# Edge-attention phase: order of the three per-group PSUM turns and copies, and the waits of the vector products on them

A Trainium2 kernel in raw Bass, reviewed for correctness before it was run.

## The reference

~~~python
import numpy as np
import jax
import jax.numpy as jnp
def _softmax(x, axis=-1):
    return jax.nn.softmax(x, axis=axis)
def _gelu(x):
    return jax.nn.gelu(x, approximate=True)
def _silu(x):
    return jax.nn.silu(x)
def _sigmoid(x):
    return jax.nn.sigmoid(x)
def _layernorm(x, axis=-1, eps=1e-05):
    m = jnp.mean(x, axis=axis, keepdims=True)
    v = jnp.var(x, axis=axis, keepdims=True)
    return (x - m) / jnp.sqrt(v + eps)
def _scatter_add(tgt, idx, src, axis=0):
    return tgt.at[idx].add(src)
def _segment_sum(src, seg, n):
    return jax.ops.segment_sum(src, seg, n)
kernel_name = 'mk_gnn_preln_d4_gnn_r8_617a9c'
def setup_inputs(seed: int=0):
    np.random.seed(seed)
    _w = jnp.asarray
    def _rec_inputs():
        import jax
        import jax.numpy as jnp
        _gk = jax.random.key(seed)
        x = -0.000202 + 1 * jax.random.normal(jax.random.fold_in(_gk, 1), (6250, 128), jnp.float32)
        src = jax.random.randint(jax.random.fold_in(_gk, 2), (100000,), 0, 6250, jnp.int32)
        dst = jnp.minimum((6250 * jax.random.uniform(jax.random.fold_in(_gk, 3), (100000,)) ** 2.0).astype(jnp.int32), 49999)
        _o = jnp.argsort(dst, stable=True)
        src = src[_o]
        dst = dst[_o]
        edge_attr_128 = -8.513e-05 + 0.999844 * jax.random.normal(jax.random.fold_in(_gk, 12), (100000, 128), jnp.float32)
        edge_weight = jax.random.uniform(jax.random.fold_in(_gk, 14), (100000,), jnp.float32, 0.0, 1)
        edge_weight1 = jax.random.uniform(jax.random.fold_in(_gk, 15), (100000, 1), jnp.float32, 0.0, 0.999998)
        return (x, src, dst, edge_attr_128, edge_weight, edge_weight1)
    x, src, dst, edge_attr_128, edge_weight, edge_weight1 = _rec_inputs()
    def _L0_gnn_setup():
        import jax, jax.numpy as jnp
        import numpy as np
        N = 6250
        E = 100000
        D_IN = 128
        D_HID = 128
        NUM_LAYERS = 3
        def _gcn_layer(h, src, dst, norm, W, b, n):
            h = h @ W
            msg = h[src] * norm[:, None]
            out = jax.ops.segment_sum(msg, dst, num_segments=n)
            return out + b
        key = jax.random.key(seed)
        ks = jax.random.split(key, 8)
        x = jax.random.normal(ks[0], (N, D_IN), dtype=jnp.float32)
        edge_index = jax.random.randint(ks[1], (2, E), 0, N, dtype=jnp.int64)
        edge_weight = jnp.ones((E,), dtype=jnp.float32)
        def w(k, fi, fo):
            return jax.random.normal(k, (fi, fo), dtype=jnp.float32) * (1.0 / np.sqrt(fi))
        W0 = w(ks[2], D_IN, D_HID)
        b0 = jnp.zeros((D_HID,), dtype=jnp.float32)
        W1 = w(ks[3], D_HID, D_HID)
        b1 = jnp.zeros((D_HID,), dtype=jnp.float32)
        W2 = w(ks[4], D_HID, D_HID)
        b2 = jnp.zeros((D_HID,), dtype=jnp.float32)
        return {'x': x, 'edge_index': edge_index, 'edge_weight': edge_weight, 'W0': W0, 'b0': b0, 'W1': W1, 'b1': b1, 'W2': W2, 'b2': b2}
    _L0_gnn_all = _L0_gnn_setup()
    _L0_gnn_in = {k: v for k, v in _L0_gnn_all.items() if k in ('W0', 'b0', 'W1', 'b1', 'W2', 'b2')}
    del _L0_gnn_all
    def _L1_gnn_setup():
        import jax, jax.numpy as jnp
        import numpy as np
        EPS = 0.0
        key = jax.random.key(seed)
        kx, ke, kw, k1, k2 = jax.random.split(key, 5)
        N, E, D, H = (12500, 75000, 128, 128)
        x = jax.random.normal(kx, (N, D), dtype=jnp.float32)
        edge_index = jax.random.randint(ke, (2, E), 0, N, dtype=jnp.int64)
        edge_weight = jax.random.uniform(kw, (E,), dtype=jnp.float32)
        W1 = jax.random.normal(k1, (D, H), dtype=jnp.float32) * (1.0 / np.sqrt(D))
        b1 = jnp.zeros((H,), dtype=jnp.float32)
        W2 = jax.random.normal(k2, (H, D), dtype=jnp.float32) * (1.0 / np.sqrt(H))
        b2 = jnp.zeros((D,), dtype=jnp.float32)
        return {'x': x, 'edge_index': edge_index, 'edge_weight': edge_weight, 'W1': W1, 'b1': b1, 'W2': W2, 'b2': b2}
    _L1_gnn_all = _L1_gnn_setup()
    _L1_gnn_in = {k: v for k, v in _L1_gnn_all.items() if k in ('W1', 'b1', 'W2', 'b2')}
    del _L1_gnn_all
    def _L2_gnn_setup():
        import jax, jax.numpy as jnp
        import numpy as np
        import math
        NUM_HEADS = 8
        HEAD_DIM = 16
        SCALE = 1.0 / math.sqrt(HEAD_DIM)
        def _segment_softmax(logits, seg, num):
            m = jax.ops.segment_max(logits, seg, num_segments=num)
            m = jax.lax.stop_gradient(jnp.where(jnp.isfinite(m), m, 0.0))
            e = jnp.exp(logits - m[seg])
            den = jax.ops.segment_sum(e, seg, num_segments=num)
            den = jnp.where(den == 0, 1.0, den)
            return e / den[seg]
        key = jax.random.key(seed)
        ks = jax.random.split(key, 9)
        N, E, F = (6250, 80000, 128)
        node_h = jax.random.normal(ks[0], (N, F), jnp.float32)
        edge_h = jax.random.normal(ks[1], (E, F), jnp.float32)
        distance = jax.random.uniform(ks[2], (E, 1), jnp.float32, minval=0.1, maxval=1.0)
        src = jax.random.randint(ks[3], (E,), 0, N, jnp.int32)
        dst = jax.random.randint(ks[4], (E,), 0, N, jnp.int32)
        def lin(k):
            kw, kb = jax.random.split(k)
            W = jax.random.normal(kw, (F, F), jnp.float32) / math.sqrt(F)
            b = jax.random.normal(kb, (F,), jnp.float32) * 0.02
            return (W, b)
        Wq, bq = lin(ks[5])
        Wk, bk = lin(ks[6])
        Wv, bv = lin(ks[7])
        Wo, bo = lin(ks[8])
        lam = jnp.array(1.0, jnp.float32)
        return dict(node_h=node_h, edge_h=edge_h, distance=distance, Wq=Wq, bq=bq, Wk=Wk, bk=bk, Wv=Wv, bv=bv, Wo=Wo, bo=bo, lam=lam, src=src, dst=dst)
    _L2_gnn_all = _L2_gnn_setup()
    _L2_gnn_in = {k: v for k, v in _L2_gnn_all.items() if k in ('Wq', 'bq', 'Wk', 'bk', 'Wv', 'bv', 'Wo', 'bo', 'lam')}
    del _L2_gnn_all
    def _L3_gnn_setup():
        import jax, jax.numpy as jnp
        import numpy as np
        EPS = 1e-12
        key = jax.random.key(seed)
        k1, k2, k3, k4, k5 = jax.random.split(key, 5)
        N, E, D = (12500, 200000, 128)
        x = jax.random.normal(k1, (N, D), dtype=jnp.float32)
        edge_index = jax.random.randint(k2, (2, E), 0, N, dtype=jnp.int64)
        W_l = jax.random.normal(k3, (D, D), dtype=jnp.float32) * 0.05
        b_l = jax.random.normal(k4, (D,), dtype=jnp.float32) * 0.05
        W_r = jax.random.normal(k5, (D, D), dtype=jnp.float32) * 0.05
        return {'x': x, 'edge_index': edge_index, 'W_l': W_l, 'b_l': b_l, 'W_r': W_r}
    _L3_gnn_all = _L3_gnn_setup()
    _L3_gnn_in = {k: v for k, v in _L3_gnn_all.items() if k in ('W_l', 'b_l', 'W_r')}
    del _L3_gnn_all
    return {'x': x, 'src': src, 'dst': dst, 'edge_attr_128': edge_attr_128, 'edge_weight': edge_weight, 'edge_weight1': edge_weight1, 'L0_gnn_W0': _L0_gnn_in['W0'], 'L0_gnn_b0': _L0_gnn_in['b0'], 'L0_gnn_W1': _L0_gnn_in['W1'], 'L0_gnn_b1': _L0_gnn_in['b1'], 'L0_gnn_W2': _L0_gnn_in['W2'], 'L0_gnn_b2': _L0_gnn_in['b2'], 'L1_gnn_W1': _L1_gnn_in['W1'], 'L1_gnn_b1': _L1_gnn_in['b1'], 'L1_gnn_W2': _L1_gnn_in['W2'], 'L1_gnn_b2': _L1_gnn_in['b2'], 'L2_gnn_Wq': _L2_gnn_in['Wq'], 'L2_gnn_bq': _L2_gnn_in['bq'], 'L2_gnn_Wk': _L2_gnn_in['Wk'], 'L2_gnn_bk': _L2_gnn_in['bk'], 'L2_gnn_Wv': _L2_gnn_in['Wv'], 'L2_gnn_bv': _L2_gnn_in['bv'], 'L2_gnn_Wo': _L2_gnn_in['Wo'], 'L2_gnn_bo': _L2_gnn_in['bo'], 'L2_gnn_lam': _L2_gnn_in['lam'], 'L3_gnn_W_l': _L3_gnn_in['W_l'], 'L3_gnn_b_l': _L3_gnn_in['b_l'], 'L3_gnn_W_r': _L3_gnn_in['W_r']}
def reference(x, src, dst, edge_attr_128, edge_weight, edge_weight1, L0_gnn_W0, L0_gnn_b0, L0_gnn_W1, L0_gnn_b1, L0_gnn_W2, L0_gnn_b2, L1_gnn_W1, L1_gnn_b1, L1_gnn_W2, L1_gnn_b2, L2_gnn_Wq, L2_gnn_bq, L2_gnn_Wk, L2_gnn_bk, L2_gnn_Wv, L2_gnn_bv, L2_gnn_Wo, L2_gnn_bo, L2_gnn_lam, L3_gnn_W_l, L3_gnn_b_l, L3_gnn_W_r):
    import jax
    import jax.numpy as jnp
    def _L0_gnn_ref(x, edge_index, edge_weight, W0, b0, W1, b1, W2, b2):
        import jax, jax.numpy as jnp
        import numpy as np
        N = 6250
        E = 100000
        D_IN = 128
        D_HID = 128
        NUM_LAYERS = 3
        def _gcn_layer(h, src, dst, norm, W, b, n):
            h = h @ W
            msg = h[src] * norm[:, None]
            out = jax.ops.segment_sum(msg, dst, num_segments=n)
            return out + b
        n = x.shape[0]
        loop = jnp.arange(n, dtype=edge_index.dtype)
        src = jnp.concatenate([edge_index[0], loop])
        dst = jnp.concatenate([edge_index[1], loop])
        ew = jnp.concatenate([edge_weight, jnp.ones((n,), dtype=edge_weight.dtype)])
        deg = jax.ops.segment_sum(ew, dst, num_segments=n)
        dis = jnp.where(deg > 0, jax.lax.rsqrt(deg), 0.0)
        norm = dis[src] * ew * dis[dst]
        z = x
        for W, b in ((W0, b0), (W1, b1), (W2, b2)):
            z = _gcn_layer(z, src, dst, norm, W, b, n)
            z = jax.nn.relu(z)
        return z
    def _L1_gnn_ref(x, edge_index, edge_weight, W1, b1, W2, b2):
        import jax, jax.numpy as jnp
        import numpy as np
        EPS = 0.0
        N = x.shape[0]
        src, dst = (edge_index[0], edge_index[1])
        msg = edge_weight[:, None] * x[src]
        agg = jax.ops.segment_sum(msg, dst, num_segments=N)
        out = (1.0 + EPS) * x + agg
        h = jax.nn.relu(out @ W1 + b1)
        return h @ W2 + b2
    def _L2_gnn_ref(node_h, edge_h, distance, Wq, bq, Wk, bk, Wv, bv, Wo, bo, lam, src, dst):
        import jax, jax.numpy as jnp
        import numpy as np
        import math
        NUM_HEADS = 8
        HEAD_DIM = 16
        SCALE = 1.0 / math.sqrt(HEAD_DIM)
        def _segment_softmax(logits, seg, num):
            m = jax.ops.segment_max(logits, seg, num_segments=num)
            m = jax.lax.stop_gradient(jnp.where(jnp.isfinite(m), m, 0.0))
            e = jnp.exp(logits - m[seg])
            den = jax.ops.segment_sum(e, seg, num_segments=num)
            den = jnp.where(den == 0, 1.0, den)
            return e / den[seg]
        N = node_h.shape[0]
        q = (node_h @ Wq.T + bq).reshape(N, NUM_HEADS, HEAD_DIM)
        k = (edge_h @ Wk.T + bk).reshape(-1, NUM_HEADS, HEAD_DIM)
        v = (node_h @ Wv.T + bv).reshape(N, NUM_HEADS, HEAD_DIM)
        qs, qd = (q[src], q[dst])
        in_m = jnp.sum(qs * k, axis=-1)
        out_m = jnp.sum(qd * k, axis=-1)
        diag_m = jnp.sum(qs * qd, axis=-1)
        att = jnp.power(distance, lam)
        score = (_segment_softmax(in_m * SCALE, dst, N) + _segment_softmax(out_m * SCALE, dst, N) + _segment_softmax(diag_m * SCALE, dst, N)) * att
        h = jax.ops.segment_sum(score[..., None] * v[dst], dst, num_segments=N)
        h = h.reshape(N, NUM_HEADS * HEAD_DIM)
        out = h @ Wo.T + bo
        return jax.nn.leaky_relu(out, negative_slope=0.1)
    def _L3_gnn_ref(x, edge_index, W_l, b_l, W_r):
        import jax, jax.numpy as jnp
        import numpy as np
        EPS = 1e-12
        N = x.shape[0]
        src, dst = (edge_index[0], edge_index[1])
        msg_sum = jax.ops.segment_sum(x[src], dst, num_segments=N)
        deg = jax.ops.segment_sum(jnp.ones_like(dst, dtype=x.dtype), dst, num_segments=N)
        agg = msg_sum / jnp.maximum(deg, 1.0)[:, None]
        out = agg @ W_l.T + b_l + x @ W_r.T
        norm = jnp.sqrt(jnp.sum(out * out, axis=-1, keepdims=True))
        return out / jnp.maximum(norm, EPS)
    edge_index = jnp.stack([src, dst])
    h = jnp.maximum(_layernorm(x, axis=-1), 0.0)
    x = x + _L0_gnn_ref(h, edge_index, edge_weight, L0_gnn_W0, L0_gnn_b0, L0_gnn_W1, L0_gnn_b1, L0_gnn_W2, L0_gnn_b2)
    h = jnp.maximum(_layernorm(x, axis=-1), 0.0)
    x = x + _L1_gnn_ref(h, edge_index, edge_weight, L1_gnn_W1, L1_gnn_b1, L1_gnn_W2, L1_gnn_b2)
    h = jnp.maximum(_layernorm(x, axis=-1), 0.0)
    x = x + _L2_gnn_ref(h, edge_attr_128, edge_weight1, L2_gnn_Wq, L2_gnn_bq, L2_gnn_Wk, L2_gnn_bk, L2_gnn_Wv, L2_gnn_bv, L2_gnn_Wo, L2_gnn_bo, L2_gnn_lam, src, dst)
    h = jnp.maximum(_layernorm(x, axis=-1), 0.0)
    x = x + _L3_gnn_ref(h, edge_index, L3_gnn_W_l, L3_gnn_b_l, L3_gnn_W_r)
    return x
_drawn_inputs = setup_inputs
def setup_inputs(seed=0):
    import zlib
    import numpy as np
    out = dict(_drawn_inputs(seed))
    spreads = {'L0_gnn_b0': (0.0, 0.1),
     'L0_gnn_b1': (0.0, 0.1),
     'L0_gnn_b2': (0.0, 0.1),
     'L1_gnn_b1': (0.0, 0.516),
     'L1_gnn_b2': (0.0, 0.336)}
    factors = {'edge_attr_128': 4.721,
     'L2_gnn_Wq': 4.61,
     'L2_gnn_bq': 47.143,
     'L2_gnn_Wk': 4.7,
     'L2_gnn_bk': 64.0,
     'L2_gnn_bv': 8.0,
     'L2_gnn_bo': 21.367,
     'L3_gnn_W_l': 23.822,
     'L3_gnn_b_l': 64.0,
     'L3_gnn_W_r': 18.891}
    for name, (base, spread) in spreads.items():
        noise = np.random.default_rng([zlib.crc32(name.encode()), seed]).standard_normal(out[name].shape)
        drawn = base * np.exp(spread * noise) if base else spread * noise
        out[name] = jnp.asarray(drawn.astype(out[name].dtype))
    for name, factor in factors.items():
        out[name] = (out[name] * factor).astype(out[name].dtype)
    return out
~~~

## The kernel before

This version passed the check below.

Parts that the change does not touch are left out, as marked.

~~~python
import math
from contextlib import ExitStack
import concourse.bass as bass
from concourse import mybir
F32 = mybir.dt.float32
BF16 = mybir.dt.bfloat16
I32 = mybir.dt.int32
ALU = mybir.AluOpType
ACT = mybir.ActivationFunctionType
AX = mybir.AxisListType
P = 128
D = 128
HEADS = 8
HEAD_DIM = D // HEADS
SCALE = 1.0 / math.sqrt(HEAD_DIM)
LN_EPS = 1e-5
NORM_EPS = 1e-12
SLOPE = 0.1
BIG = 1e30
PS_BANKS = 8
BANK = 512
GROUP = BANK // P
# ... lines 23 to 28 left out
class Engine:
# ... lines 30 to 39 left out
    def wait(self, *tokens):
        for token in tokens:
            if token is None:
                continue
            handle, count = token
            if self.seen.get(id(handle), 0) < count:
                self.seen[id(handle)] = count
                self.queue.append(lambda e, h=handle, c=count: e.wait_ge(h, c))
# ... lines 48 to 50 left out
def build(nc, x_in, src_in, dst_in, attr_in, ew_in, dist_in, W0, b0, W1, b1, W2, b2,
          G1, c1, G2, c2, Wq, bq, Wk, bk, Wv, bv, Wo, bo, lam, Wl, bl, Wr, out):
    N = x_in.shape[0]
    E = src_in.shape[0]
    NB = ceil_div(N, P)
    NP = NB * P
    LAST = N - (NB - 1) * P
    NT = ceil_div(E, P)
    OVER = NT * P - E
    QUADS = 4
    NS = ceil_div(NT + NB - 1, QUADS * GROUP) * QUADS * GROUP
    SR = ceil_div(NS, P)
    QS = NS // QUADS
    FIELDS = 5
    DST, BEFORE, AFTER, SRC, WEIGHT = range(FIELDS)
    ctx = ExitStack()
    with ctx:
        def sb(name, shape, dt=F32):
            return ctx.enter_context(nc.sbuf_tensor(name, shape, dt))
        def sem(name):
            return ctx.enter_context(nc.semaphore(name))
        def lane(name):
            return Lane(sem(name))
        VE = Engine("vector", sem("vector_done"))
        AE = Engine("scalar", sem("scalar_done"))
        PE = Engine("tensor", sem("tensor_done"))
        GE = Engine("gpsimd", sem("gpsimd_done"))
        SP = Engine("sync", sem("sync_done"))
        edge_tiles = nc.dram_tensor("edge_tiles", [NT, FIELDS * P], I32).ap()
        PLAN = 2
        plan_rows = nc.dram_tensor("plan_rows", [PLAN, SR * P], I32).ap()
        rel_rows = nc.dram_tensor("rel_rows", [SR * P, P], BF16).ap()
        att_flat = nc.dram_tensor("att_flat", [E], F32).ap()
        att_tiles = nc.dram_tensor("att_tiles", [NT, P], F32).ap()
        step_masks = nc.dram_tensor("step_masks", [3, SR * P, P], F32).ap()
        table = [nc.dram_tensor(f"table{i}", [NP, D], F32).ap() for i in range(2)]
# ... lines 87 to 89 left out
        X = sb("X", [P, NB, D])
        QV = sb("QV", [P, NB, D])
        ACCW = 3 * 3 * HEADS
        SOFT = 3 * HEADS
        work = sb("work", [P, max(QUADS * NB * ACCW, 2 * NB * D)])
        AGG = work[:, 0:NB * D].rearrange("p (b d) -> p b d", b=NB)
        Y = work[:, NB * D:2 * NB * D].rearrange("p (b d) -> p b d", b=NB)
# ... lines 97 to 103 left out
        WI = {n: i for i, n in enumerate(["W0", "W1", "W2", "G1", "G2", "Wq", "Wk", "Wv", "Wo", "Wl", "Wr"])}
        bias = sb("bias", [P, 9, P])
        BI = {n: i for i, n in enumerate(["b0", "b1", "b2", "c1", "c2", "bq", "bv", "bo", "bl"])}
# ... lines 107 to 114 left out
        SLOTS = 10
        HOTS = 4
# ... lines 117 to 119 left out
        NX = 15880
        pool = sb("pool", [P, NX])
        psum = ctx.enter_context(nc.psum_tensor("psum", [P, PS_BANKS, BANK], F32))
# ... lines 123 to 154 left out
        WHOLE = (NT - 1) * P
# ... lines 156 to 198 left out
        DR = max(d for d in range(1, P + 1) if E % d == 0)
        DC = E // DR
# ... lines 201 to 237 left out
        ROWS = o + 3 * NT
# ... lines 239 to 364 left out
        for arr, dest in ((rel, rel_col), (ew_f, ew_col), (srcf, src_col), (endr, end_col)):
            for lo in range(0, SR, GROUP):
                hi = min(SR, lo + GROUP)
                b = n % 4
                PE.wait(free.get(b))
                for i in range(lo, hi):
                    t = PE.do(lambda e, arr=arr, i=i, lo=lo, b=b: e.transpose(
# ... lines 372 to 376 left out
        PARTS = 4
        PER = BANK // PARTS
        SRW = SR * P
# ... lines 380 to 394 left out
        HB = 8
# ... lines 396 to 539 left out
        REGS = 16
        def aggregate(source, stored, weighted, agg_free, start=None):
            VE.wait(plan_ready, *agg_free)
            acc_tok = start or VE.do(lambda e: e.memset(AGG, 0.0))
            GE.wait(*stored)
            PE.wait(*agg_free)
            mm = []
            def gather(s):
                if s >= SLOTS:
                    GE.wait(mm[s - SLOTS])
                return GE.dma(lambda e: e.indirect_dma_start(
                    out=gath[:, s % SLOTS, :], out_offset=None, in_=source[:, :],
                    in_offset=bass.IndirectOffsetOnAxis(ap=src_col[:, s:s + 1], axis=0),
                    bounds_check=NP - 1, oob_is_err=False), slot_lane[s % SLOTS])
            def one_hot(s):
                if s >= HOTS:
                    VE.wait(mm[s - HOTS])
                return VE.do(lambda e: e.tensor_scalar(
                    hot[:, s % HOTS, :], iota_f[:, :], rel_col[:, s:s + 1], ew_col[:, s:s + 1] if weighted else None,
                    ALU.is_equal, ALU.mult if weighted else ALU.bypass))
            gathered = []
            hots = []
            for s in range(NS + 2):
                if s < NS:
                    gathered.append(gather(s))
                    hots.append(one_hot(s))
                    PE.wait(hots[s], gathered[s])
                    PE.wait(bank_free[s % 4])
                    mm.append(PE.do(lambda e, s=s: e.matmul(psum[:, s % 4, 0:D], hot[:, s % HOTS, :], gath[:, s % SLOTS, :],
                                                            start=True, stop=True)))
                if s >= 2:
                    a = s - 2
                    if a % REGS == 0:
                        blocks = load_blocks(VE, a, REGS)
                    VE.wait(mm[a], acc_tok)
                    def add(e, a=a, blocks=blocks):
                        b = blocks[a % REGS]
                        return e.tensor_tensor(AGG[:, bass.ds(b, 1), :], AGG[:, bass.ds(b, 1), :],
                                               psum[:, a % 4, 0:D].rearrange("p (a d) -> p a d", a=1), ALU.add)
                    acc_tok = VE.do(add)
                    bank_free[a % 4] = acc_tok
            return acc_tok
        VE.wait(x_tok)
        AE.wait(cols_tok)
        normalise = layer_norm(AGG, norm_stats(0, NB))
        def gcn_table(which):
            def post(g, lo, hi, views, t):
                VE.wait(t, dis_tok)
                t = VE.do(lambda e: e.tensor_tensor(Y[:, lo:hi, :], views[0], col_bc(dis, lo, hi), ALU.mult))
                stored.append(store_table(table[which], Y[:, lo:hi, :], g, lo, hi, t))
                AE.wait(t)
                started.append(AE.do(lambda e: e.activation(AGG[:, lo:hi, :], Y[:, lo:hi, :], ACT.Copy)))
                return t
            return post
        for layer, (w, b) in enumerate((("W0", "b0"), ("W1", "b1"), ("W2", "b2"))):
            stored, started = [], []
            dense([AGG], [[(0, w)]], (lambda g: [normalise(g), wt_tok]) if layer == 0 else (lambda g: [bias_add(g)]),
                  gcn_table(layer % 2), ACT.Copy if layer == 0 else ACT.Relu)
            end = aggregate(table[layer % 2], stored[-4:], True, [(PE.done, PE.count)], started[-1])
            def bias_add(g, b=b, end=end):
                VE.wait(end)
                for i in range(*groups[g]):
                    t = VE.do(lambda e, i=i: e.scalar_tensor_tensor(AGG[:, i, :], AGG[:, i, :], dis[:, i:i + 1],
                                                                    bias[:, BI[b], :], ALU.mult, ALU.add))
                return t
        for g, (lo, hi) in enumerate(groups):
            VE.wait(bias_add(g))
            t = VE.do(lambda e, lo=lo, hi=hi: e.scalar_tensor_tensor(X[:, lo:hi, :], AGG[:, lo:hi, :], 0.0, X[:, lo:hi, :],
                                                                     ALU.max, ALU.add))
            VE.wait(t)
            stats = norm_stats(lo, hi)
        normalise = layer_norm(AGG, stats)
        stored = []
        for g, (lo, hi) in enumerate(groups):
            normed = normalise(g)
            stored.append(store_table(table[1], AGG[:, lo:hi, :], g, lo, hi, normed))
        tok = aggregate(table[1], stored[-4:], True, stored[-4:], normed)
        hidden = []
        def gin_hidden(g, lo, hi, views, t):
            VE.wait(t)
            hidden.append(VE.do(lambda e: e.tensor_tensor(Y[:, lo:hi, :], views[0], bias_of("c1", hi - lo), ALU.add)))
            return hidden[-1]
        def gin_out(g, lo, hi, views, t):
            nonlocal stats
            VE.wait(t)
            free = VE.do(lambda e: e.tensor_tensor(AGG[:, lo:hi, :], views[0], bias_of("c2", hi - lo), ALU.add))
            VE.wait(free)
            t = VE.do(lambda e: e.tensor_tensor(X[:, lo:hi, :], X[:, lo:hi, :], AGG[:, lo:hi, :], ALU.add))
            VE.wait(t)
            stats = norm_stats(lo, hi)
            return free
        dense([AGG], [[(0, "G1")]], lambda g: [tok], gin_hidden)
        dense([Y], [[(0, "G2")]], lambda g: [hidden[g]], gin_out, ACT.Relu)
        normalise = layer_norm(AGG, stats)
        stored = []
        def q_nodes(g, lo, hi, views, t):
            VE.wait(t)
            t = VE.do(lambda e: e.tensor_tensor(QV[:, lo:hi, :], views[0], bias_of("bq", hi - lo), ALU.add))
            stored.append(store_table(table[0], QV[:, lo:hi, :], g, lo, hi, t))
            return t
        dense([AGG], [[(0, "Wq")]], lambda g: [normalise(g)], q_nodes)
        q_done = [(PE.done, PE.count), (AE.done, AE.count), (VE.done, VE.count)] + stored[-4:]
        o = 0
        def take(n, *shape):
            nonlocal o
            view = pool[:, o:o + n * math.prod(shape)]
            o += n * math.prod(shape)
            names = [f"a{i}" for i in range(len(shape) + 1)]
            return view.rearrange(f"p ({' '.join(names)}) -> p {' '.join(names)}",
                                  **{k: s for k, s in zip(names, (n,) + shape)})
        q_src = gath
        SLOT2 = 8
        q_block = take(SLOT2, D)
        rel_all = take(3, BANK // 2)
        expand = take(2, BANK)
        attr = take(SLOT2, D)
        attr_t = take(2, BANK)
        qsrc_t = take(2, BANK)
        qdst_t = take(2, BANK)
        prod = take(3, BANK)
        masks = take(2, 3, BANK)
        m_run = take(2, BANK + 1)
        den_run = take(2, BANK)
        num_run = take(2, BANK)
        expo = take(1, BANK)
        ends = take(2, 3 * P)
        assert o <= NX, o
        ROUNDS = QS // GROUP
        rel_lane = [lane(f"rel{i}") for i in range(3)]
        at_lane = [lane(f"attr{i}") for i in range(SLOT2)]
        mask_lane = [lane(f"mask{i}") for i in range(2)]
        B_ATTR, B_QS, B_QD, B_K, B_END, B_SUM = range(6)
        B_LOGIT = (6, 7)
        VE.wait(*q_done)
        VE.do(lambda e: e.memset(soft_acc, 0.0))
        VE.do(lambda e: e.memset(m_run[:, 1, BANK:BANK + 1], -BIG))
        VE.do(lambda e: e.memset(den_run[:, 1, BANK - 1:BANK], 0.0))
        init_tok = VE.do(lambda e: e.memset(num_run[:, 1, BANK - 1:BANK], 0.0))
        for eng in (GE, SP, PE, AE):
            eng.wait(*q_done)
            eng.wait(init_tok)
        SP.wait(plan_reg_tok, masks_tok, att_masks_tok)
        free = {}
        gs_free = [None] * SLOTS
        qb_free = [None] * SLOT2
        at_free = [None] * SLOT2
        hot_free = [None] * HOTS
        NG = ROUNDS * QUADS
        def group_steps(g):
            first = (g % QUADS) * QS + (g // QUADS) * GROUP
            return range(first, first + GROUP)
        def fetch_places(g):
            if g >= NG:
                return None
            steps = group_steps(g)
            SP.wait(free.get(("rel", g % 3)))
            rel_tok = SP.dma(lambda e: e.dma_start(
                rel_all[:, g % 3, :].bitcast(BF16),
                spread(rel_rows[steps[0]:steps[0] + GROUP, :].rearrange("(a s) e -> a (s e)", a=1), 0, P)), rel_lane[g % 3])
            return rel_tok
        def fetch(g):
            steps = group_steps(g)
            regs = load_plan(SP, 1, steps[0], GROUP, E - P, "the plan takes the smaller of the tile's first edge and E - P")
            tokens = []
            for j, s in enumerate(steps):
                n = g * GROUP + j
                GE.wait(gs_free[n % SLOTS])
                a = GE.dma(lambda e, s=s, n=n: e.indirect_dma_start(
                    out=q_src[:, n % SLOTS, :], out_offset=None, in_=table[0][:, :],
                    in_offset=bass.IndirectOffsetOnAxis(ap=src_col[:, s:s + 1], axis=0),
                    bounds_check=NP - 1, oob_is_err=False), slot_lane[n % SLOTS])
                SP.wait(at_free[n % SLOT2])
                c = SP.dma(lambda e, j=j, n=n: e.dma_start(attr[:, n % SLOT2, :], attr_in[bass.ds(regs[j], P), :]),
                           at_lane[n % SLOT2])
                tokens.append((a, c))
            return tokens
        def block_rows(g):
            if g >= NG:
                return None
            blocks = load_blocks(AE, group_steps(g)[0], GROUP)
            for j in range(GROUP):
                slot = (g * GROUP + j) % SLOT2
                AE.wait(qb_free[slot])
                t = AE.do(lambda e, j=j, slot=slot: e.activation(q_block[:, slot:slot + 1, :], QV[:, bass.ds(blocks[j], 1), :],
                                                                 ACT.Copy))
            return t
        def expand_one_hot(g, rel_tok):
            VE.wait(rel_tok, free.get(("expand", g % 2)))
            t = free[("rel", g % 3)] = VE.do(lambda e: e.tensor_scalar(expand[:, g % 2, :], rel_all[:, g % 3, :].bitcast(BF16),
                                                                       part_no[:, 0:1], None, ALU.is_equal))
            return t
        def load_masks(r):
            SP.wait(free.get(("masks", r % 2)))
            for q in range(QUADS):
                s0 = q * QS + r * GROUP
                t = SP.dma(lambda e, q=q, s0=s0: e.dma_start(
                    masks[32 * q:32 * (q + 1), r % 2, :, :],
                    spread(step_masks[:, s0:s0 + GROUP, :].rearrange("k (a s) e -> a k (s e)", a=1), 0, 32)), mask_lane[r % 2])
            return t
        def transpose_group(g, tokens, expand_tok, block_tok):
            two = g % 2
            copied = []
            for k, (source, slot_free, which, bank, dest) in enumerate((
                    (attr, at_free, 1, B_ATTR, attr_t), (q_src, gs_free, 0, B_QS, qsrc_t), (q_block, qb_free, None, B_QD, qdst_t))):
                slots = source.shape[1]
                PE.wait(free.get(bank))
                if bank == B_QD:
                    PE.wait(expand_tok, block_tok)
                for j in range(GROUP):
                    n = g * GROUP + j
                    PE.wait(None if which is None else tokens[j][which])
                    into = psum[:, bank, j * P:(j + 1) * P]
                    if bank == B_QD:
                        t = PE.do(lambda e, n=n, j=j, into=into: e.matmul(
                            into, q_block[:, n % SLOT2, :], expand[:, two, j * P:(j + 1) * P], start=True, stop=True))
                    else:
                        t = PE.do(lambda e, source=source, n=n, slots=slots, into=into: e.transpose(
                            into, source[:, n % slots, :], ident[:, :]))
                    slot_free[n % slots] = t
                if bank == B_QD:
                    free[("expand", two)] = t
                AE.wait(t, free.get((bank, two)))
                t = AE.do(lambda e, dest=dest, bank=bank: e.activation(dest[:, two, :], psum[:, bank, :], ACT.Copy))
                if bank != B_QS:
                    free[bank] = t
                copied.append(t)
            return copied
        def keys(g, copied):
            PE.wait(copied[0], free.get(B_K))
            t = PE.do(lambda e: e.matmul(psum[:, B_K, :], weights[:, WI["Wk"], :], attr_t[:, g % 2, :], start=True, stop=True))
            free[(B_ATTR, g % 2)] = t
            return t
        def products(g, copied, key_tok):
            two = g % 2
            VE.wait(copied[2], free.get(("prod", 2)))
            p2 = VE.do(lambda e: e.tensor_tensor(prod[:, 2, :], psum[:, B_QS, :], qdst_t[:, two, :], ALU.mult))
            VE.wait(key_tok, copied[1], free.get(("prod", 0)))
            p0 = VE.do(lambda e: e.scalar_tensor_tensor(prod[:, 0, :], psum[:, B_K, :], bk_col[:, 0:1], qsrc_t[:, two, :],
                                                        ALU.add, ALU.mult))
            VE.wait(free.get(("prod", 1)))
            p1 = VE.do(lambda e: e.scalar_tensor_tensor(prod[:, 1, :], psum[:, B_K, :], bk_col[:, 0:1], qdst_t[:, two, :],
                                                        ALU.add, ALU.mult))
            free[B_QS] = p2
            free[B_K] = free[(B_QS, two)] = free[(B_QD, two)] = p1
            return ((2, p2), (0, p0), (1, p1))
        def logits(g, made, copied):
            r, q = divmod(g, QUADS)
            key_tok = None
            bank = B_LOGIT[r % 2]
            PE.wait(free.get(bank))
            for n, (k, p) in enumerate(made):
                if n == 2 and g + 1 < NG:
                    key_tok = keys(g + 1, copied)
                PE.wait(p)
                t = free[("prod", k)] = PE.do(lambda e, k=k, n=n: e.matmul(
                    psum[32 * q:32 * (q + 1), bank, :], head_sum[:, k, :], prod[:, k, :], start=(n == 0), stop=(n == 2),
                    tile_position=(0, 32 * q)))
            return t, key_tok
        soft = {}
        def softmax_part(r, part, ready):
            cur, old = r % 2, 1 - r % 2
            m_now, m_before = m_run[:, cur, 1:BANK + 1], m_run[:, cur, 0:BANK]
            invalid, starts, factor = (masks[:, cur, k, :] for k in range(3))
            if part == 0:
                VE.wait(ready, soft["masks", r])
                t = free[B_LOGIT[cur]] = VE.do(lambda e: e.tensor_tensor(invalid, psum[:, B_LOGIT[cur], :], invalid, ALU.add))
                VE.wait(free.get(("runs", cur)))
                c = VE.do(lambda e: e.tensor_copy(m_run[:, cur, 0:1], m_run[:, old, BANK:BANK + 1]))
                VE.wait(t, c)
                soft["m", r] = VE.do(lambda e: e.tensor_tensor_scan(m_now, starts, invalid, m_run[:, cur, 0:1], ALU.add, ALU.max))
            elif part == 1:
                VE.wait(soft["m", r])
                soft["below", r] = VE.do(lambda e: e.tensor_tensor(expo[:, 0, :], invalid, m_now, ALU.subtract))
                soft["restart", r] = VE.do(lambda e: e.tensor_tensor(starts, m_before, starts, ALU.add))
            elif part == 2:
                VE.wait(soft["restart", r])
                soft["drop", r] = VE.do(lambda e: e.tensor_tensor(starts, starts, m_now, ALU.subtract))
                VE.wait(soft["exp", r])
                soft["weighted", r] = VE.do(lambda e: e.tensor_tensor(factor, expo[:, 0, :], factor, ALU.mult))
            else:
                VE.wait(soft["carry", r])
                soft["den", r] = VE.do(lambda e: e.tensor_tensor_scan(den_run[:, cur, :], starts, expo[:, 0, :],
                                                       den_run[:, old, BANK - 1:BANK], ALU.mult, ALU.add))
                VE.wait(soft["weighted", r])
                soft["num", r] = free[("masks", cur)] = VE.do(lambda e: e.tensor_tensor_scan(
                    num_run[:, cur, :], starts, factor, num_run[:, old, BANK - 1:BANK], ALU.mult, ALU.add))
        def softmax_exp(r, part):
            starts = masks[:, r % 2, 1, :]
            if part == 1:
                AE.wait(soft["below", r])
                soft["exp", r] = AE.do(lambda e: e.activation(expo[:, 0, :], expo[:, 0, :], ACT.Exp))
            else:
                AE.wait(soft["drop", r])
                soft["carry", r] = AE.do(lambda e: e.activation(starts, starts, ACT.Exp))
        def chunk_of(g):
            r, q = divmod(g - 1, QUADS)
            return (r - 2, q) if 0 <= r - 2 < ROUNDS else None
        ON_VECTOR = 1
        def ends_one_hot(r, j):
            half = j % 2
            here = hot[:, half * QUADS:(half + 1) * QUADS, :]
            AE.wait(free.get(("hot", half)))
            VE.wait(free.get(("hot", half)))
            for q in range(QUADS):
                s = q * QS + r * GROUP + j
                if q < ON_VECTOR:
                    on_vector = VE.do(lambda e, s=s, q=q: e.tensor_scalar(here[:, q, :], iota_f[:, :], end_col[:, s:s + 1], None,
                                                                          ALU.is_equal))
                else:
                    t = AE.do(lambda e, s=s, q=q: e.activation(here[:, q, :], iota_f[:, :], ACT.Abs, scale=-1.0,
                                                               bias=end_col[:, s:s + 1]))
            AE.wait(t)
            part = here[:, ON_VECTOR:QUADS, :]
            return on_vector, AE.do(lambda e: e.activation(part, part, ACT.Relu, scale=-1.0, bias=1.0))
        def ends_transpose(r, j):
            cur, two = r % 2, j % 2
            PE.wait(soft["num", r], free.get(B_END))
            for k, run in enumerate((m_run[:, cur, 1:BANK + 1], den_run[:, cur, :], num_run[:, cur, :])):
                t = PE.do(lambda e, k=k, run=run: e.transpose(psum[:, B_END, k * P:(k + 1) * P], run[:, j * P:(j + 1) * P],
                                                              ident[:, :]))
            free[("runs", cur)] = t
            AE.wait(t, free.get(("ends", two)))
            t = free[B_END] = AE.do(lambda e: e.activation(ends[:, two, :], psum[:, B_END, 0:3 * P], ACT.Copy))
            return t
        def ends_product(r, j, values_tok, one_hot_tok):
            two = j % 2
            values = ends[:, two, :].rearrange("p (k q c) -> p k q c", k=3, q=QUADS)
            PE.wait(values_tok, *one_hot_tok, free.get(B_SUM))
            for q in range(QUADS):
                t = PE.do(lambda e, q=q: e.matmul(
                    psum[:, B_SUM, q * ACCW:(q + 1) * ACCW].rearrange("p (k c) -> p k c", k=3), hot[:, two * QUADS + q, :],
                    values[:, :, q, 0:SOFT], start=True, stop=True))
            free[("ends", two)] = free[("hot", two)] = t
            return t
        def ends_add(r, j, ready, blocks, tok):
            VE.wait(ready)
            for q in range(QUADS):
                VE.wait(tok[q])
                def add(e, q=q):
                    into = soft_acc[:, q, bass.ds(blocks[q][j], 1), :]
                    return e.tensor_tensor(into, into, psum[:, B_SUM, q * ACCW:(q + 1) * ACCW].rearrange("p (a c) -> p a c", a=1),
                                           ALU.add)
                tok[q] = VE.do(add)
            free[B_SUM] = tok[QUADS - 1]
        acc = [init_tok] * QUADS
        places = {i: fetch_places(i) for i in range(3)}
        expanded = {0: expand_one_hot(0, places[0]), 1: expand_one_hot(1, places[1])}
        block_toks = {0: block_rows(0), 1: block_rows(1)}
        copied = transpose_group(0, fetch(0), expanded[0], block_toks[0])
        key_tok = keys(0, copied)
        summed = one_hot_tok = None
        for g in range(NG + 2 * QUADS + 2):
            r, q = divmod(g, QUADS)
            chunk, chunk_before, chunk_next = chunk_of(g), chunk_of(g - 1), chunk_of(g + 1)
            if chunk_before:
                if chunk_before[1] == 0:
                    blocks = [load_blocks(VE, k * QS + chunk_before[0] * GROUP, GROUP) for k in range(QUADS)]
            if g < NG:
                prods = products(g, copied, key_tok)
            part_round, part = divmod(g - 1, QUADS)
            if 1 <= part_round <= ROUNDS:
                softmax_part(part_round - 1, part, soft["logits", part_round - 1])
            if chunk_before:
                ends_add(*chunk_before, summed, blocks, acc)
            if chunk:
                values_tok = ends_transpose(*chunk)
            if g + 1 < NG:
                copied = transpose_group(g + 1, fetch(g + 1), expanded[g + 1], block_toks[g + 1])
            one_hot_now = one_hot_tok
            if chunk_next:
                one_hot_tok = ends_one_hot(*chunk_next)
            if g + 2 < NG:
                places[g + 3] = fetch_places(g + 3)
                expanded[g + 2] = expand_one_hot(g + 2, places[g + 2])
                block_toks[g + 2] = block_rows(g + 2)
            if g < NG:
                last_logit, key_tok = logits(g, prods, copied)
            if chunk:
                summed = ends_product(*chunk, values_tok, one_hot_now)
            if 1 <= part_round <= ROUNDS and part in (1, 2):
                softmax_exp(part_round - 1, part)
            if g < NG and q == 2:
                soft["masks", r] = load_masks(r)
            if g < NG and q == QUADS - 1:
                soft["logits", r] = last_logit
        acc_tok = (VE.done, VE.count)
        VE.wait(acc_tok)
        NC = NB * SOFT
        JOIN = 8 * BANK
        assert JOIN + 4 * NC + QUADS * NB <= NX
        big_m, sum_d, sum_n, tmp3 = (pool[:, JOIN + k * NC:JOIN + (k + 1) * NC].rearrange("p (b c) -> p b c", b=NB)
                                     for k in range(4))
        absent = pool[:, JOIN + 4 * NC:JOIN + 4 * NC + QUADS * NB]
        by_node = work[:, 0:QUADS * NB * ACCW].rearrange("p (n c) -> p n c", c=ACCW)
        m_all, den_all, num_all = (by_node[:, :, k * SOFT:(k + 1) * SOFT] for k in range(3))
        VE.wait((PE.done, PE.count), (AE.done, AE.count))
        GE.wait((PE.done, PE.count))
        t = VE.do(lambda e: e.tensor_scalar(absent, den_all[:, :, 0], 0.5, -BIG, ALU.is_lt, ALU.mult))
        VE.wait(t)
        t = VE.do(lambda e: e.tensor_tensor(m_all, m_all, spread(absent.rearrange("p (n a) -> p n a", a=1), 2, SOFT), ALU.add))
        VE.wait(t)
        t = VE.do(lambda e: e.tensor_tensor(big_m, soft_acc[:, 0, :, 0:SOFT], soft_acc[:, 1, :, 0:SOFT], ALU.max))
        for q in range(2, QUADS):
            VE.wait(t)
            t = VE.do(lambda e, q=q: e.tensor_tensor(big_m, big_m, soft_acc[:, q, :, 0:SOFT], ALU.max))
        VE.wait(t)
        for q in range(QUADS):
            t = VE.do(lambda e, q=q: e.tensor_tensor(soft_acc[:, q, :, 0:SOFT], soft_acc[:, q, :, 0:SOFT], big_m, ALU.subtract))
            AE.wait(t)
            scale = AE.do(lambda e, q=q: e.activation(soft_acc[:, q, :, 0:SOFT], soft_acc[:, q, :, 0:SOFT], ACT.Exp))
            GE.wait(scale)
            num_tok = GE.do(lambda e, q=q: e.tensor_tensor(soft_acc[:, q, :, 2 * SOFT:3 * SOFT], soft_acc[:, q, :, 2 * SOFT:3 * SOFT],
                                                           soft_acc[:, q, :, 0:SOFT], ALU.mult))
        VE.wait(scale)
        t = VE.do(lambda e: e.tensor_tensor(den_all, den_all, m_all, ALU.mult))
        VE.wait(t)
        for k, total, ready in ((1, sum_d, None), (2, sum_n, num_tok)):
            VE.wait(ready)
            t = VE.do(lambda e, k=k, total=total: e.tensor_tensor(
                total, soft_acc[:, 0, :, k * SOFT:(k + 1) * SOFT], soft_acc[:, 1, :, k * SOFT:(k + 1) * SOFT], ALU.add))
            for q in range(2, QUADS):
                VE.wait(t)
                t = VE.do(lambda e, k=k, q=q, total=total: e.tensor_tensor(
                    total, total, soft_acc[:, q, :, k * SOFT:(k + 1) * SOFT], ALU.add))
            VE.wait(t)
        t = VE.do(lambda e: e.scalar_tensor_tensor(sum_d, sum_d, 0.0, sum_d, ALU.is_equal, ALU.add))
        VE.wait(t)
        t = VE.do(lambda e: e.reciprocal(sum_d, sum_d))
        VE.wait(t)
        t = VE.do(lambda e: e.tensor_tensor(sum_n, sum_n, sum_d, ALU.mult))
        VE.wait(t)
        score = tmp3[:, :, 0:HEADS]
        t = VE.do(lambda e: e.tensor_tensor(score, sum_n[:, :, 0:HEADS], sum_n[:, :, HEADS:2 * HEADS], ALU.add))
        VE.wait(t)
        t_score = VE.do(lambda e: e.tensor_tensor(score, score, sum_n[:, :, 2 * HEADS:3 * HEADS], ALU.add))
        weighted = []
        def v_score(g, lo, hi, views, t):
# ... lines 977 to 1050 left out
_NAMES = ["x", "src", "dst", "edge_attr_128", "edge_weight", "edge_weight1", "L0_gnn_W0", "L0_gnn_b0", "L0_gnn_W1",
# ... lines 1052 to 1054 left out
def kernel(**inputs):
# ... lines 1056 to 1060 left out
    for name in _NAMES:
# ... lines 1062 to 1065 left out
        args.append(nc.dram_tensor(name, a.shape, mybir.dt.from_np(a.dtype), kind="ExternalInput").ap())
    out = nc.dram_tensor("out", arrays["x"].shape, F32, kind="ExternalOutput").ap()
# ... lines 1068 to 1071 left out
~~~

## The change

The change lets the vector engine start the product of source and destination queries earlier in each group. The destination block is now expanded and copied before the gathered source rows are transposed. The first product then needs only the copied `qdst_t` and the finished source transposes, which it reads directly from PSUM. ScalarE's copy of the source bank into `qsrc_t` leaves that path and is waited for only by the second product.

~~~diff
--- before.py
+++ after.py
@@ -739,9 +739,9 @@
         def transpose_group(g, tokens, expand_tok, block_tok):
             two = g % 2
             copied = []
             for k, (source, slot_free, which, bank, dest) in enumerate((
-                    (attr, at_free, 1, B_ATTR, attr_t), (q_src, gs_free, 0, B_QS, qsrc_t), (q_block, qb_free, None, B_QD, qdst_t))):
+                    (attr, at_free, 1, B_ATTR, attr_t), (q_block, qb_free, None, B_QD, qdst_t), (q_src, gs_free, 0, B_QS, qsrc_t))):
                 slots = source.shape[1]
                 PE.wait(free.get(bank))
                 if bank == B_QD:
                     PE.wait(expand_tok, block_tok)
@@ -757,24 +757,25 @@
                             into, source[:, n % slots, :], ident[:, :]))
                     slot_free[n % slots] = t
                 if bank == B_QD:
                     free[("expand", two)] = t
+                turned = t
                 AE.wait(t, free.get((bank, two)))
                 t = AE.do(lambda e, dest=dest, bank=bank: e.activation(dest[:, two, :], psum[:, bank, :], ACT.Copy))
                 if bank != B_QS:
                     free[bank] = t
                 copied.append(t)
-            return copied
+            return *copied, turned
         def keys(g, copied):
             PE.wait(copied[0], free.get(B_K))
             t = PE.do(lambda e: e.matmul(psum[:, B_K, :], weights[:, WI["Wk"], :], attr_t[:, g % 2, :], start=True, stop=True))
             free[(B_ATTR, g % 2)] = t
             return t
         def products(g, copied, key_tok):
             two = g % 2
-            VE.wait(copied[2], free.get(("prod", 2)))
+            VE.wait(copied[1], copied[3], free.get(("prod", 2)))
             p2 = VE.do(lambda e: e.tensor_tensor(prod[:, 2, :], psum[:, B_QS, :], qdst_t[:, two, :], ALU.mult))
-            VE.wait(key_tok, copied[1], free.get(("prod", 0)))
+            VE.wait(key_tok, copied[2], free.get(("prod", 0)))
             p0 = VE.do(lambda e: e.scalar_tensor_tensor(prod[:, 0, :], psum[:, B_K, :], bk_col[:, 0:1], qsrc_t[:, two, :],
                                                         ALU.add, ALU.mult))
             VE.wait(free.get(("prod", 1)))
             p1 = VE.do(lambda e: e.scalar_tensor_tensor(prod[:, 1, :], psum[:, B_K, :], bk_col[:, 0:1], qdst_t[:, two, :],
~~~

## The check

The check is the build for the chip, then a run in the instruction-level simulator with its race detector on. The run must end, and the outputs must be finite and agree with the reference within bounds. The ways it can end:

A. it passes
B. a data race: two accesses to the same memory (SBUF, PSUM or DRAM) that nothing orders, a PSUM bank conflict among them
C. a semaphore race: a wait that different increments can meet, or an increment or clear that is not ordered with a wait and can change what the wait sees
D. deadlock or hang: instructions wait on each other for ever, whether the build finds the cycle, the simulator stops, or the run times out
E. NaN or inf turns up in an output or on the way
F. wrong values: finite, but they differ from the reference by more than the check allows
G. a read of memory that was never written or still holds another tile's data, or an access out of bounds
H. the build refuses the kernel: no space, an operand or instruction that the hardware rules do not allow, or a check of the builder such as low-precision accumulation
I. the chip stops the program with an error

## The review, before the run

**Tuple and indices.** `copied` is now (attr copy, QD copy, QS copy, `turned`). After the last loop turn, `turned` is the PE token of the fourth QS transpose. `keys` still uses `copied[0]`. `p0` waits `copied[2]`, the `qsrc_t` copy. `p2` waits `copied[1]` for `qdst_t` and `copied[3]` for the bank contents. The data needed is present in each case, so values and written bits look right.

**SBUF destinations.** `qsrc_t` and `qdst_t` halves are protected by `AE.wait(t, free.get((bank, two)))`, which is `p1` of group g-2. `p1` is the last reader of `qdst_t` and follows `p0`, the reader of `qsrc_t`, in VE order, so this is safe. `slot_free`, `("expand", two)` and the gather slots keep their tokens.

**Deadlock.** The new PE order is attr, QD, QS. QD needs `expand_tok` and `block_tok`, both issued earlier. QS needs `p2` of the previous group, which depends on earlier PE and AE work only. No cycle was found.

**Bank B_QS, AE against VE.** After the QS transposes of group g, two instructions read this bank. One is AE's `e.activation(dest[:, two, :], psum[:, bank, :], ACT.Copy)` and the other is VE's `p2` on `psum[:, B_QS, :]`. Before the change, `p2` waited for the QD copy, which followed the QS copy in AE's queue, so the QS copy had finished. Now the QD copy comes first, and `VE.wait(copied[1], copied[3], ...)` covers neither the start nor the end of the QS copy.

Both instructions become ready at the same moment, when the last QS transpose lands, and both read all 128 partitions of the bank. The Trainium skill's PSUM page says two engines on one bank and quadrant collide even when both only read. `p0` does wait for `copied[2]`, but it comes after `p2`. Nothing earlier in the VE queue covers it either.

**Bank B_QS, PE against AE.** The bank is released by `free[B_QS] = p2`, and `if bank != B_QS: free[bank] = t` leaves AE's copy out. That was sound while `p2` implied the copy was done. Now PE needs some other edge from the QS copy of group g before it transposes group g+1.

- For g >= 1 there is one by accident. `block_rows(g+1)` is queued on AE in trip g-1 after `transpose_group(g)`, and PE waits `block_tok` before QD, hence before QS.
- For g = 0 there is none. `block_toks = {0: block_rows(0), 1: block_rows(1)}` is queued before `transpose_group(0, ...)`.

In trip 0, PE's waits on AE reach at most the QD copy of group 0, through `free[B_QD]`. The QS copy is the next AE count. `fetch(1)` adds nothing, because slots 4 to 7 are first uses. So PE's QS transposes of group 1 may write the bank while AE's copy of group 0 still reads it. This is a write against a read on the same bytes with no order, whatever view is taken of two reads.

**Other banks.** B_ATTR and B_QD are released by their AE copies. B_K is released by `p1`, which follows `p0` in VE order. The logit, end and sum banks are untouched.

**Numerics, shapes and build.** Operands, dtypes and shapes are unchanged. `p2` still takes one PSUM input and one SBUF input. `return *copied, turned` is valid Python.

The least trustworthy place is `VE.wait(copied[1], copied[3], free.get(("prod", 2)))` together with `free[B_QS] = p2`. AE's read of B_QS is no longer ordered against VE in any group, nor against PE from group 0 to group 1. In practice the copy is probably early enough for finite, correct values, so the race detector is what should object first.

Chances: A 9%, B 85%, C 1%, D 1%, E 0.5%, F 1%, G 0.5%, H 0.5%, I 1.5%.

Forecast: B

## The result

The version failed with a data race.

~~~text
PsumBankConflict: PSUM bank conflict (core 0): Activation READ(psum) and the earlier DVE READ(psum) both use PSUM bank 1, partitions 0-31, and nothing orders them: the earlier instruction is DVE instruction #8166 and engine Activation is only synchronized with DVE instructions through #8164. Two engines may not access one 2048-byte PSUM bank within the same 32-partition quadrant at the same time, reads included and whether or not their bytes overlap (here partitions 0-127 on DVE and 0-127 on Activation): the bank is one single-ported RAM per partition and the hardware does not arbitrate. On trn2 the NEFF runs to completion and NRT reports TRAINIUM_NC_ERROR_TYPE_PSUM_COLLISION (NRT_EXEC_COMPLETED_WITH_ERR, code 1004), a colliding read can return corrupted data and a colliding Activation or DVE write is mostly dropped; measured for every pairing of a PE write, an Activation read or write and a DVE read or write in one block, clean across quadrants and across banks. Order the two with a semaphore wait, or put them on different banks. (neuron-cc's scheduler fences such pairs, in a pass concourse does not run; Tile serializes the accesses to each PSUM bank.)
Prior Instruction I-42792 : DVE TensorTensor wait:S[tensor_done]>=4827 out=[dt.float32@pool_set+7936:[[15880, 128], [1, 512]]] in=[dt.float32@psum_set+512:[[4096, 128], [1, 512]], dt.float32@pool_set+5888:[[15880, 128], [1, 512]]] op=AluOpType.mult  update:S[vector_done]++1
Current Instruction I-67030 : ACT Activation wait:S[tensor_done]>=4827 out=[dt.float32@pool_set+4864:[[15880, 128], [1, 512]]] in=[dt.float32@psum_set+512:[[4096, 128], [1, 512]], 0, 1, 0] func=ActivationFunctionType.Copy  update:S[scalar_done]++1
~~~

## The repair

A later version passed the same check. Against the failing version:

~~~diff
--- before.py
+++ after.py
@@ -734,61 +734,60 @@
                 s0 = q * QS + r * GROUP
                 t = SP.dma(lambda e, q=q, s0=s0: e.dma_start(
                     masks[32 * q:32 * (q + 1), r % 2, :, :],
                     spread(step_masks[:, s0:s0 + GROUP, :].rearrange("k (a s) e -> a k (s e)", a=1), 0, 32)), mask_lane[r % 2])
             return t
         def transpose_group(g, tokens, expand_tok, block_tok):
             two = g % 2
             copied = []
             for k, (source, slot_free, which, bank, dest) in enumerate((
-                    (attr, at_free, 1, B_ATTR, attr_t), (q_block, qb_free, None, B_QD, qdst_t), (q_src, gs_free, 0, B_QS, qsrc_t))):
+                    (attr, at_free, 1, B_ATTR, attr_t), (q_src, gs_free, 0, B_QS, qsrc_t), (q_block, qb_free, None, B_QD, qdst_t))):
                 slots = source.shape[1]
                 PE.wait(free.get(bank))
                 if bank == B_QD:
                     PE.wait(expand_tok, block_tok)
                 for j in range(GROUP):
                     n = g * GROUP + j
                     PE.wait(None if which is None else tokens[j][which])
                     into = psum[:, bank, j * P:(j + 1) * P]
                     if bank == B_QD:
                         t = PE.do(lambda e, n=n, j=j, into=into: e.matmul(
                             into, q_block[:, n % SLOT2, :], expand[:, two, j * P:(j + 1) * P], start=True, stop=True))
                     else:
                         t = PE.do(lambda e, source=source, n=n, slots=slots, into=into: e.transpose(
                             into, source[:, n % slots, :], ident[:, :]))
                     slot_free[n % slots] = t
                 if bank == B_QD:
                     free[("expand", two)] = t
-                turned = t
                 AE.wait(t, free.get((bank, two)))
                 t = AE.do(lambda e, dest=dest, bank=bank: e.activation(dest[:, two, :], psum[:, bank, :], ACT.Copy))
                 if bank != B_QS:
                     free[bank] = t
                 copied.append(t)
-            return *copied, turned
+            return copied
         def keys(g, copied):
             PE.wait(copied[0], free.get(B_K))
             t = PE.do(lambda e: e.matmul(psum[:, B_K, :], weights[:, WI["Wk"], :], attr_t[:, g % 2, :], start=True, stop=True))
             free[(B_ATTR, g % 2)] = t
             return t
         def products(g, copied, key_tok):
             two = g % 2
-            VE.wait(copied[1], copied[3], free.get(("prod", 2)))
-            p2 = VE.do(lambda e: e.tensor_tensor(prod[:, 2, :], psum[:, B_QS, :], qdst_t[:, two, :], ALU.mult))
-            VE.wait(key_tok, copied[2], free.get(("prod", 0)))
+            VE.wait(key_tok, copied[1], free.get(("prod", 0)))
             p0 = VE.do(lambda e: e.scalar_tensor_tensor(prod[:, 0, :], psum[:, B_K, :], bk_col[:, 0:1], qsrc_t[:, two, :],
                                                         ALU.add, ALU.mult))
+            VE.wait(copied[2], free.get(("prod", 2)))
+            p2 = VE.do(lambda e: e.tensor_tensor(prod[:, 2, :], psum[:, B_QS, :], qdst_t[:, two, :], ALU.mult))
             VE.wait(free.get(("prod", 1)))
             p1 = VE.do(lambda e: e.scalar_tensor_tensor(prod[:, 1, :], psum[:, B_K, :], bk_col[:, 0:1], qdst_t[:, two, :],
                                                         ALU.add, ALU.mult))
             free[B_QS] = p2
             free[B_K] = free[(B_QS, two)] = free[(B_QD, two)] = p1
-            return ((2, p2), (0, p0), (1, p1))
+            return ((0, p0), (2, p2), (1, p1))
         def logits(g, made, copied):
             r, q = divmod(g, QUADS)
             key_tok = None
             bank = B_LOGIT[r % 2]
             PE.wait(free.get(bank))
             for n, (k, p) in enumerate(made):
                 if n == 2 and g + 1 < NG:
                     key_tok = keys(g + 1, copied)
                 PE.wait(p)
~~~

## Which parts matter

Each of these was run through the same check:

- the repair without its part at lines 761 to 761 (from `turned = t`) of the failing version: passed the check
- the repair without its part at lines 785 to 785 (from `return ((2, p2), (0, p0), (1, p1))`) of the failing version: passed the check
- only the part of the repair at lines 743 to 743 (from `(attr, at_free, 1, B_ATTR, attr_t), (q_block, qb_free, None, B_QD, qds`) of the failing version: failed with a data race ("RaceCondition: Single-core race (core 0) / WRITE(pool) without proper synchronization with prior op READ(pool) which is DVE instruction #8166, but this WRITE is only synchronized with DVE instructions through #8164. / Prior Instruction I-42792 : DVE TensorTensor wait:S[tensor_done]>=4827 out=[dt.float32@pool_set+7936:[[15880, 128], [1, 512]]] in=[dt.float32@psum_set+512:[[4096, 128], [1, 512]], dt.float32@pool_set+5888:[[15880, 128], [1, 512]]] op=AluOpType.mult  update:S[vector_done]++1")
- only the part of the repair at lines 767 to 767 (from `return *copied, turned`) of the failing version: was refused by the build ("IndexError: list index out of range /   line 1069, in kernel: build(nc, *args, out) /   line 899, in build: prods = products(g, copied, key_tok)")
- only the part of the repair at lines 775 to 780 (from `VE.wait(copied[1], copied[3], free.get(("prod", 2)))`) of the failing version: failed with a data race ("RaceCondition: Single-core race (core 0) / READ(pool) without proper synchronization with prior op WRITE(pool) which is Activation instruction #307, but this READ is only synchronized with Activation instructions through #306. / Prior Instruction I-66615 : ACT Activation wait:S[tensor_done]>=4827 out=[dt.float32@pool_set+4864:[[15880, 128], [1, 512]]] in=[dt.float32@psum_set+512:[[4096, 128], [1, 512]], 0, 1, 0] func=ActivationFunctionType.Copy  update:S[scalar_done]++1")
- the repair without its part at lines 743 to 743 (from `(attr, at_free, 1, B_ATTR, attr_t), (q_block, qb_free, None, B_QD, qds`) of the failing version: failed with a data race ("RaceCondition: Single-core race (core 0) / READ(pool) without proper synchronization with prior op WRITE(pool) which is Activation instruction #307, but this READ is only synchronized with Activation instructions through #306. / Prior Instruction I-66615 : ACT Activation wait:S[tensor_done]>=4827 out=[dt.float32@pool_set+4864:[[15880, 128], [1, 512]]] in=[dt.float32@psum_set+512:[[4096, 128], [1, 512]], 0, 1, 0] func=ActivationFunctionType.Copy  update:S[scalar_done]++1")

## Why

The fault is an ordering edge that disappeared when two turns of a loop were swapped. Before the change the tuple in `transpose_group` ran attr, B_QS, B_QD. `p2` waited for `copied[2]`, the copy out of B_QD. That copy follows the B_QS copy in the scalar engine's queue, so one wait also proved that the scalar engine had finished reading B_QS.

After the change the order is attr, B_QD, B_QS, and `p2` waits with `VE.wait(copied[1], copied[3], free.get(("prod", 2)))`. `copied[1]` is the B_QD copy and now comes before the B_QS copy. `copied[3]` is `turned`, the last B_QS transpose on the tensor engine. Neither says anything about the B_QS copy. `p0` waits for `copied[2]`, the B_QS copy, but only after `p2` has been issued.

So when the transposes land, two engines may read one bank at once. The tool shows both instructions behind the same wait, `S[tensor_done]>=4827`. Both read `psum_set+512`, which is bank 1, B_QS. The pool offsets agree with the `take` calls: 4864 is `qsrc_t` half 0, 5888 is `qdst_t` half 0, and 7936 is `prod[:, 2, :]`.

Half 0 means an even group, and the counts fit group 0. There the vector engine's last operations before `p2` are `expand_one_hot(0)`, `expand_one_hot(1)` and then `p2`. If `p2` is #8166, the first one-hot is #8164. The tensor engine waits for it before the B_QD matmuls, and through them the scalar engine knows of it. That is the "only synchronized with DVE instructions through #8164".

The repair restores the old tuple order and, in the hunk at 775 to 780, the wait on `copied[2]` for `p2` and on `copied[1]` for `p0`. The two belong together, and the runs show it:

- With the tuple order alone, `copied[3]` is the last B_QD matmul and nothing makes `p2` wait for the copy into `qdst_t`. The run reports a write to `pool` against that read.
- With the hunk at 775 to 780 alone, or with the whole repair except the tuple order, `p0` waits for the B_QD copy while it reads `qsrc_t`. The scalar engine's #307, the copy into `qsrc_t`, is not covered by a wait through #306.

This is a cure. The B_QS copy is finished before `p2` starts, so `free[B_QS] = p2` again means that both readers have left the bank. It therefore also closes the gap in which the tensor engine could rewrite the bank for group 1 while the copy of group 0 still read it. That gap follows from the code; no run above reports it.

Removing `turned = t` and the new order of the returned products are not needed: the repair passes with the one left out and, in another run, with the other left out. `return copied` alone only breaks `copied[3]`, hence the `IndexError`; the repair without it was not run. Moving `p0` ahead of `p2` was not run alone, but the version before the change passed with `p2` first, so the move is not part of the cure.

The evidence does not settle what values the failing version would have produced, nor how far apart the two reads fall in time.

## On a chip

Yes, if the two reads overlap, which the identical wait makes likely. The Trainium skill's page "PSUM — Partial Sum Buffer" measures ScalarE-read against VectorE-read on one bank and quadrant as a hardware error (status 1004) with mostly wrong data for the colliding readers, and the tool message gives the same status and says that a colliding read can return corrupted data; no chip run of this kernel is shown.

## The review in hindsight

The forecast B was right, and the place it trusted least is the place the tool named. The step that decided it was asking what the old `p2` wait had implied: the B_QD copy "followed the QS copy in AE's queue, so the QS copy had finished". The review then saw that the new waits cover "neither the start nor the end of the QS copy". It also noticed that both instructions become ready when the last transpose lands, which fits the shared `S[tensor_done]>=4827`.

Its second finding, the tensor engine rewriting the bank between groups 0 and 1, follows from the code but did not come up in the run, which stopped at the read pair.

One doubtful point is the closing remark, "In practice the copy is probably early enough for finite, correct values". For a chip it conflicts with the review's own finding that the two reads become ready together, and with the measured behaviour of colliding reads, which mostly return wrong data; no run shows what values the simulator would have given. The ordering argument behind the forecast did not depend on it.

## What to carry to other kernels

When instructions of one in-order engine are reordered, list every wait that used a later one as proof that an earlier one had finished, and check each again. A buffer's release token that names one reader covers a second reader on another engine only if the first is ordered, directly or through other waits, after the second has finished. In PSUM, two engines that read the same bank and quadrant need an order as well, so waiting for the producer alone is not enough. When positions in a returned list change, change the order and every index that uses it together.
